# A change to a kernel

A Trainium2 kernel in raw Bass. Each change is traced through the code before it is run; then its result is given, and at the end why.

## The reference

~~~python
import numpy as np
import jax
import jax.numpy as jnp
def _softmax(x, axis=-1):
    return jax.nn.softmax(x, axis=axis)
def _gelu(x):
    return jax.nn.gelu(x, approximate=True)
def _silu(x):
    return jax.nn.silu(x)
def _sigmoid(x):
    return jax.nn.sigmoid(x)
def _layernorm(x, axis=-1, eps=1e-05):
    m = jnp.mean(x, axis=axis, keepdims=True)
    v = jnp.var(x, axis=axis, keepdims=True)
    return (x - m) / jnp.sqrt(v + eps)
def _scatter_add(tgt, idx, src, axis=0):
    return tgt.at[idx].add(src)
def _segment_sum(src, seg, n):
    return jax.ops.segment_sum(src, seg, n)
kernel_name = 'mk_adj_resnorm_d1_adj_r2_46f6d3'
def setup_inputs(seed: int=0):
    np.random.seed(seed)
    _w = jnp.asarray
    def _rec_inputs():
        import jax
        import jax.numpy as jnp
        _gk = jax.random.key(seed)
        x = -0.000929 + 1 * jax.random.normal(jax.random.fold_in(_gk, 1), (8192, 128), jnp.float32)
        _a = jax.random.bernoulli(jax.random.fold_in(_gk, 2), 0.000488281, (8192, 8192))
        _a = jnp.logical_or(_a, jnp.swapaxes(_a, -1, -2))
        _a = jnp.logical_or(_a, jnp.eye(8192, dtype=bool))
        _af = _a.astype(jnp.float32)
        _af = _af * jax.random.uniform(jax.random.fold_in(_gk, 3), (8192, 8192), jnp.float32, 0.05, 1)
        adj = _af
        return (x, adj)
    x, adj = _rec_inputs()
    def _L0_gnn_setup():
        import jax, jax.numpy as jnp
        import numpy as np
        N, IN_F, OUT_F = (4096, 128, 128)
        key = jax.random.key(seed)
        k1, k2, k3 = jax.random.split(key, 3)
        x = jax.random.normal(k1, (N, IN_F), dtype=jnp.float32)
        adj = jax.random.uniform(k2, (N, N), dtype=jnp.float32)
        limit = np.sqrt(6.0 / (IN_F + OUT_F)).astype(np.float32)
        weight = jax.random.uniform(k3, (IN_F, OUT_F), dtype=jnp.float32, minval=-limit, maxval=limit)
        return {'x': x, 'adj': adj, 'weight': weight}
    _L0_gnn_all = _L0_gnn_setup()
    _L0_gnn_in = {k: v for k, v in _L0_gnn_all.items() if k in ('weight',)}
    del _L0_gnn_all
    return {'x': x, 'adj': adj, 'L0_gnn_weight': _L0_gnn_in['weight']}
def reference(x, adj, L0_gnn_weight):
    import jax
    import jax.numpy as jnp
    def _L0_gnn_ref(x, adj, weight):
        import jax, jax.numpy as jnp
        import numpy as np
        N, IN_F, OUT_F = (4096, 128, 128)
        degree = jnp.sum(adj, axis=1)
        d_is = degree ** (-0.5)
        normalized_adj = d_is[:, None] * adj * d_is[None, :]
        support = x @ weight
        out = normalized_adj @ support
        return out
    x = _layernorm(x + _L0_gnn_ref(x, adj, L0_gnn_weight), axis=-1)
    return x
_drawn_inputs = setup_inputs
def setup_inputs(seed=0):
    import zlib
    import numpy as np
    out = dict(_drawn_inputs(seed))
    spreads = {}
    factors = {}
    for name, (base, spread) in spreads.items():
        noise = np.random.default_rng([zlib.crc32(name.encode()), seed]).standard_normal(out[name].shape)
        drawn = base * np.exp(spread * noise) if base else spread * noise
        out[name] = jnp.asarray(drawn.astype(out[name].dtype))
    for name, factor in factors.items():
        out[name] = (out[name] * factor).astype(out[name].dtype)
    return out
~~~

## The kernel

This version passes the check below. Parts that the changes do not touch are left out, as marked.

~~~python
from collections import deque
from contextlib import ExitStack
import concourse.bass as bass
from concourse import mybir
F32 = mybir.dt.float32
F32R = mybir.dt.float32r
ALU = mybir.AluOpType
ACT = mybir.ActivationFunctionType
AX_X = mybir.AxisListType.X
P = 128
N = 8192
F = 128
B = 4
C = B * P
S = N // C
H = 2
EPS = 1e-5
CELLS = 18
FAR_W = 4
NEAR = (5, 3, 3, 3, 2, 4, 3, 3, 2, 3, 1, 1, 1, 2, 1, 0)
RETIRED = 3
RETIRE_AT = (10, 11)
STREAM_LEAD = 3.5
KEPT_DUE, KEPT_STEP = 6, 0
PIECE_DUE, PIECE_STEP = 12, 1.1
TAIL = 2
PREPARE_AT = S - 1 - TAIL
EXTRA = 5
OPENING = 3
RESIDENT = (3, 7, 11, 13, 14, 15)
ROTATING = 2
RESULTS = 4
STORE_LAG = 8
X_LEAD = 10
XG = 4
FIRST_SPLIT = 5
SPLITS = {5: 4, 6: 3, 7: 5, 8: 6, 9: 8, 10: 9, 11: 9, 12: 8, 13: 14, 14: 13, 15: 8}
SPLIT_AT = {k: [2 + 14 * n // count for n in range(count)] for k, count in SPLITS.items()}
ACC_HALVES = 6
HALVES_FROM = [2 * n + 1 for n in range(ACC_HALVES)] + [12] * H * RETIRED
LAST = S - 1
BOTH = S - 2
def kept(r):
    return range(min(r, BOTH), min(S, r + NEAR[r] + 1))
def before(k):
    return k - 1 if k < LAST else BOTH - 1
def rows_of(k):
    there = [i for i in range(S - 1, -1, -1) if k in kept(i)]
    rest = [i for i in ((k + 1 + m) % S for m in range(S)) if i not in there]
    if k >= BOTH:
        return [i for i in range(S - 1, -1, -1) if BOTH in kept(i)] + [i for i in range(S) if BOTH not in kept(i)]
    held = [i for i in rest if i in RESIDENT]
    order = there + [i for i in rest if i not in RESIDENT]
    for n, i in enumerate(held[:-1 - TAIL]):
        order.insert(len(there) + 2 + 3 * n, i)
    return order + held[-1 - TAIL:]
ROWS = [rows_of(k) for k in range(S)]
PRODUCTS = [(k, pos) for k in range(BOTH) for pos in range(S)]
PRODUCTS += [(k, pos) for k in (BOTH, LAST) for pos in range(OPENING)]
PRODUCTS += [(k, pos) for pos in range(OPENING, S) for k in (BOTH, LAST)]
PRODUCT_AT = {product: n for n, product in enumerate(PRODUCTS)}
def is_kept(k, pos):
    return k in kept(ROWS[k][pos])
def is_split(k, pos):
    return k in SPLIT_AT and pos in SPLIT_AT[k]
def load_of(k, pos):
    return ("kept", ROWS[k][pos], k) if is_kept(k, pos) else ("stream", k, pos)
def is_resident(k, pos):
    return ROWS[k][pos] in RESIDENT
def is_summed(k, pos):
    return not is_kept(k, pos) and ROWS[k][pos] > k
def far_pieces(r):
    first = kept(r)[-1] + 1 + (EXTRA if r == 0 else 0)
    pieces, group = [], 0
    while first < S:
        blocks = next(w for w in (4, 2, 1) if first + w <= S)
        together = FAR_W // blocks
        pieces += [(first, blocks, b, together, group) for b in range(0, B, together)]
        first, group = first + blocks, group + 1
    return pieces
FAR = [far_pieces(r) for r in range(S)]
FAR_BEFORE = [sum(len(pieces) for pieces in FAR[:r]) for r in range(S + 1)]
PIECES = [(r, *piece) for r in range(S) for piece in FAR[r]]
SUMMED = [sum(piece[4] for piece in PIECES[:z]) for z in range(len(PIECES) + 1)]
GROUPS = [max([piece[4] + 1 for piece in pieces], default=0) for pieces in FAR]
def prepared_in(r):
    return min(r, BOTH) - 1
def due(load):
    kind, a, b = (*load, 0)[:3]
    if kind == "stream":
        return PRODUCT_AT[a, b] - STREAM_LEAD
    if kind == "kept":
        return S * prepared_in(a) + KEPT_DUE + KEPT_STEP * (b - a)
    if kind == "piece":
        r = PIECES[a][0]
        return S * (r - 1) + PIECE_DUE - PIECE_STEP * (FAR_BEFORE[r + 1] - a)
    if kind == "xs":
        return S * (a - 1) + (S // 2 if a < LAST else -0.5)
    if kind == "x":
        return PRODUCT_AT[LAST, B * a] - X_LEAD
    if kind == "store":
        return PRODUCT_AT[LAST, a] + STORE_LAG
def load_order():
    out = [("xs", 0)]
    chunks = [("kept", 0, j) for j in kept(0)] + [("extra", 0, kept(0)[-1] + 1 + n) for n in range(EXTRA)]
    pieces = [("piece", z) for z in range(FAR_BEFORE[1])]
    for n, load in enumerate(chunks):
        out += [load] + pieces[len(pieces) * n // len(chunks):len(pieces) * (n + 1) // len(chunks)]
    rest = [("stream", k, pos) for k, pos in PRODUCTS if not is_kept(k, pos)]
    rest += [("kept", r, j) for r in range(1, S) for j in kept(r)]
    rest += [("piece", z) for z in range(FAR_BEFORE[1], len(PIECES))]
    rest += [("xs", r) for r in range(1, S)] + [("x", g) for g in range(XG)] + [("store", p) for p in range(S)]
    out += sorted(rest, key=due)
    out.insert(out.index(("x", 0)) + 1, ("result",))
    return out
LOADS = load_order()
CELLED = [load for load in LOADS if load[0] not in ("xs", "store")]
def over(load):
    if load[0] == "stream":
        return PRODUCT_AT[load[1:]]
    if load[0] == "kept":
        return PRODUCT_AT[load[2], ROWS[load[2]].index(load[1])]
    if load[0] == "extra" or load[0] == "piece" and load[1] < FAR_BEFORE[1]:
        return -S + LOADS.index(load) / 2
    return due(load) + 2 if load[0] == "piece" else S * S
def cell_places():
    places, inside, retired = {}, [[] for _ in range(CELLS)], []
    for load in CELLED:
        free = sorted((over(cell[-1]) if cell else -2 * S, c) for c, cell in enumerate(inside) if c not in retired)
        if load == ("stream", *RETIRE_AT):
            retired += [c for _, c in free[:RETIRED]]
            free = free[RETIRED:]
        at = free[0][1]
        places[load] = (at, len(inside[at]), inside[at][-1] if inside[at] else None)
        inside[at].append(load)
    return places, [(c, inside[c][-1]) for c in retired]
CELL_AT, RETIRED_CELLS = cell_places()
def half_places():
    places, inside = {}, [None] * len(HALVES_FROM)
    for k, pos in PRODUCTS:
        for h in range(H if is_split(k, pos) else 0):
            free = [s for s in range(len(inside)) if HALVES_FROM[s] <= k]
            at = min(free, key=lambda s: places[inside[s]][0] if inside[s] else -1)
            places[k, pos, h] = (len(places), at, inside[at])
            inside[at] = (k, pos, h)
    return places
HALF_AT = half_places()
FOLDS = [(k, pos) for k, pos in PRODUCTS if not is_resident(k, pos) and k != BOTH]
FOLDS.append((S - 1, S))
FOLD_AT = {fold: n for n, fold in enumerate(FOLDS)}
BANK_USES = [("parts", 0)]
PREPARE_AFTER = {(r - 1, PREPARE_AT): r for r in range(1, LAST)}
PREPARE_AFTER[BOTH - 1, S - 1] = LAST
for step, at in PRODUCTS:
    if not is_resident(step, at) and step != LAST:
        BANK_USES.append(("fold", LAST if step == BOTH else step, at))
    if (step, at) in PREPARE_AFTER:
        BANK_USES.append(("parts", PREPARE_AFTER[step, at]))
BANK_USES.append(("fold", LAST, S))
BANK_USE = {use: n for n, use in enumerate(BANK_USES)}
COPIES = [pos for pos in range(S) if is_resident(LAST, pos)]
UNITS = [(p, 0, B) for p in range(LAST)] + [(LAST, 0, B // 2), (LAST, B // 2, B)]
assert not any(is_resident(k, LAST) or is_split(k, LAST) for k in (BOTH, LAST))
def plan():
    tasks = {}
    def task(name, engine, time, deps=(), rank=0.0, seen=0.15):
        tasks[name] = (engine, time, [dep for dep in deps if dep is not None], rank, seen)
        return name
    def freed(load):
        if load is None:
            return None
        return ("far", load[1]) if load[0] == "piece" else ("free", *load)
    queues = {"SP": [load for load in LOADS if load[0] != "result"], "PE": []}
    pe = queues["PE"]
    row_sums = [[] for _ in range(S)]
    highs, lows = [], []
    for load in LOADS:
        if load[0] == "xs":
            task(load, "SP", 0.25, [("scale", load[1] - 1)] if load[1] else [])
        if load[0] == "x":
            task(load, "SP", 1.0, [freed(CELL_AT[load][2])])
        if load[0] == "store":
            task(load, "SP", 0.25, [("norm", load[1])] + ([("norm", S)] if load[1] == LAST else []))
        if len(load) < 3:
            continue
        kind, a, b = load
        task(load, "SP", 1.0, [freed(CELL_AT[load][2])])
        if kind != "stream" or is_summed(a, b):
            row = ROWS[a][b] if kind == "stream" else a
            rank = 16.0 * prepared_in(row) + 10 + abs(b - a) * 0.3
            if kind == "stream":
                rank = 16.0 * a + b + 1.5
                if prepared_in(row) == a:
                    rank = min(rank, 16.0 * a + 12.5)
            task(("pair", *load), "DVE", 1.27, [load], rank, 0.0)
            task(("sum", *load), "DVE", 1.40, [("pair", *load)], -1e6)
            row_sums[row].append(("sum", *load))
        if kind == "extra":
            task(("free", *load), "none", 0.0, [("pair", *load)], 0, 0.0)
    for z, (r, _, blocks, _, together, _) in enumerate(PIECES):
        n = z - FAR_BEFORE[r]
        task(("piece", z), "SP", 1.0, [freed(CELL_AT["piece", z][2])])
        after = [("degree", r - 1)] if n == 0 and r > 0 else []
        after += [("far", z - 1)] if z else []
        task(("far", z), "ACT", together * (0.40 + 0.45 * blocks), [("piece", z)] + after,
             16.0 * (r - 1) + 11.0 * n / len(FAR[r]), 0.1)
    def bank_free(*use):
        if BANK_USE[use] < ROTATING:
            return []
        before = BANK_USES[BANK_USE[use] - ROTATING]
        return [("degree", before[1]) if before[0] == "parts" else before]
    def prepare(r):
        pe.append(task(("parts", r), "PE", 0.95, row_sums[r] + bank_free("parts", r)))
        task(("degree", r), "DVE", 0.35, [("parts", r)] + [("far", z) for z in
             range(FAR_BEFORE[r], FAR_BEFORE[r + 1])], -1000.0 + r)
        task(("power", r), "POOL", 1.5, [("degree", r)])
        two_before = [("half", BOTH - 1, S - 1, H - 1) if is_split(BOTH - 1, S - 1) else ("chunk", BOTH - 1, S - 1)]
        task(("scale", r), "ACT", 1.9 if r in SPLIT_AT else 1.3, [("power", r), ("xs", r)] +
             (two_before if r == LAST else []), -1000.0 + r, 0.2)
    def turn(u):
        p, first, end = UNITS[u]
        done = ("copy", p) if is_resident(LAST, p) else ("fold", LAST, u)
        pe.append(task(("turn", u), "PE", 0.27 * (end - first), [done] + ([("ln", u - 2)] if u >= 2 else [])))
    def layer_norm(u, at):
        p, first, end = UNITS[u]
        task(("ln", u), "DVE", 0.1 + 0.6 * (end - first), [("turn", u), ("x", p // B)] +
             ([("norm", p - 2)] if p >= 2 else []), at + 2.5)
        stored = [("store", p - RESULTS) if p >= RESULTS else freed(CELL_AT["result",][2])]
        task(("root", u), "POOL", 1.0, [("ln", u)])
        task(("shift", u), "DVE", 0.2, [("root", u)], at + 2.6)
        if u == S:
            task(("norm", u), "DVE", 0.5, [("shift", u)] + stored, at + 3)
        else:
            task(("norm", u), "ACT", 0.42 * (end - first), [("shift", u)] + stored, at + 3)
    prepare(0)
    unturned = []
    for k, pos in PRODUCTS[:-H]:
        load = ("kept", ROWS[k][pos], k) if is_kept(k, pos) else ("stream", k, pos)
        begin = [load, ("scale", k)]
        if not is_resident(k, pos) and k != LAST:
            begin += bank_free("fold", LAST if k == BOTH else k, pos)
        at = float(PRODUCT_AT[k, pos])
        if is_split(k, pos):
            for h in range(H):
                _, slot, used = HALF_AT[k, pos, h]
                if used:
                    empty = ("half", *used)
                elif slot < ACC_HALVES:
                    empty = ("parts", 2 * slot + 1)
                else:
                    empty = freed(RETIRED_CELLS[(slot - ACC_HALVES) // H][1])
                high, low = ("high", k, pos, h), ("low", k, pos, h)
                task(high, "ACT", 1.06, [load, empty] + highs[-1:], at - 2 + h * 0.1)
                summed = [("pair", *load)] if ("pair", *load) in tasks else []
                task(low, "DVE", 1.25, [high] + lows[-1:] + summed, at - 1.2 + h * 0.1)
                highs.append(high)
                lows.append(low)
                pe.append(task(("half", k, pos, h), "PE", 1.365, begin + [("low", k, pos, h)]))
                if h == 0 and pos == SPLIT_AT[k][0]:
                    task(("small", k), "DVE", 0.65, [("scale", k)], at - 2)
                    tasks["half", k, pos, h][2].append(("small", k))
            done = ("half", k, pos, H - 1)
        else:
# ... lines 264 to 287 left out
    waits, after, ready = {}, {name: [] for name in tasks}, {}
    for name, (engine, _, deps, _, _) in tasks.items():
        waits[name] = len(set(deps))
        ready.setdefault(engine, [])
        for dep in set(deps):
            after[dep].append(name)
        if not deps:
            ready[engine].append(name)
    order = {engine: [] for engine in ready}
    busy, events, now = set(), [], 0.0
    sent = deque()
    next_in = {engine: 0 for engine in queues}
    while True:
        for engine in ready:
            while ready[engine] and engine not in busy:
                if engine in queues:
                    at = next_in[engine]
                    name = queues[engine][at] if at < len(queues[engine]) else None
                    if name not in ready[engine]:
                        break
                    next_in[engine] += 1
                else:
                    name = min(ready[engine], key=lambda name: tasks[name][3])
                ready[engine].remove(name)
                order[engine].append(name)
                if engine == "SP":
                    sent.append((name, tasks[name][1]))
                elif engine == "none":
                    events.append((now, name, "seen"))
                else:
                    busy.add(engine)
                    events.append((now + tasks[name][1], name, "end"))
        if "DMA" not in busy and sent:
            name, size = sent.popleft()
            busy.add("DMA")
            events.append((now + size * 2.50, name, "moved"))
        if not events:
            break
        event = min(events, key=lambda event: event[0])
        events.remove(event)
        now, name, what = event
        if what == "moved":
            busy.remove("DMA")
            events.append((now + 2.0, name, "seen"))
        elif what == "end":
            busy.remove(tasks[name][0])
            events.append((now + tasks[name][4], name, "seen"))
        else:
            for other in after[name]:
                waits[other] -= 1
                if not waits[other]:
                    ready[tasks[other][0]].append(other)
    assert not any(waits.values())
    return order["DVE"], order["ACT"], now
VECTOR, SCALAR, _ = plan()
SUMS = [work[1:] for work in VECTOR if work[0] == "sum"]
SUM_AT = {load: n for n, load in enumerate(SUMS)}
def row_of(load):
    kind, a, b = load
    return ROWS[a][b] if kind == "stream" else a
FIRST_SUM = {}
LAST_SUM = {}
for summed in SUMS:
    FIRST_SUM.setdefault(row_of(summed), summed)
    LAST_SUM[row_of(summed)] = summed
def gnn_layernorm(nc, adj_t, adj_far, x_k, x_n, weight, out):
    with ExitStack() as ctx:
        def sb(name, shape, kind=F32):
            return ctx.enter_context(nc.sbuf_tensor(name, shape, kind))
        def psum(name, shape):
            return ctx.enter_context(nc.psum_tensor(name, shape, F32))
        def sem(name):
            return ctx.enter_context(nc.semaphore(name))
        with ExitStack() as same_place:
            cell_lo = [same_place.enter_context(nc.sbuf_tensor(f"cell_lo{i}", [P, B, C], F32R)) for i in range(CELLS)]
        cell = [sb(f"cell{i}", [P, B, C]) for i in range(CELLS)]
        out_acc = sb("out_acc", [P, S - len(RESIDENT), C])
        pair_sum = sb("pair_sum", [P, H, C])
        quad_sum = sb("quad_sum", [P, C])
        row_parts = sb("row_parts", [P, 2, C])
        scaled = sb("scaled", [P, 2, B, F])
        s_hi = sb("s_hi", [P, 2, B, F], F32R)
        s_lo = sb("s_lo", [P, 2, B, F], F32R)
        xs = sb("xs", [P, B, F])
        w_sb = sb("w_sb", [P, F])
        ones = sb("ones", [P, 1])
        minus_half = sb("minus_half", [P, B])
        far_parts = sb("far_parts", [P, B, max(GROUPS)])
        far_sum = sb("far_sum", [P, B])
        degree = sb("degree", [P, B])
        d_is = sb("d_is", [P, S, B])
        stats = sb("stats", [P, 2, B, 6])
        mean_var = sb("mean_var", [P, 2, B, 2])
        var_eps = sb("var_eps", [P, 2, B])
        rstd = sb("rstd", [P, 2, B])
        shift = sb("shift", [P, 2, B])
        row_acc_new = sb("row_acc_new", [P, 4, C])
        with nc.sbuf_tensor("row_acc_old", [P, 8, C], F32) as row_acc_old:
            with nc.sbuf_tensor("row_acc_mid", [P, 4, C], F32) as row_acc_mid:
                pass
        hi_acc = [sb(f"hi{s}", [P, H, C], F32R) for s in range(ACC_HALVES)]
        def hi(slot):
            if slot < ACC_HALVES:
                return hi_acc[slot][:, :, :]
            c, h = RETIRED_CELLS[(slot - ACC_HALVES) // H][0], (slot - ACC_HALVES) % H
            return cell_lo[c][:, h * H:h * H + H, :]
        def row_acc(r):
            if r < 8:
                return row_acc_old[:, r, :]
            return row_acc_mid[:, r - 8, :] if r < 12 else row_acc_new[:, r - 12, :]
        stage = row_acc_new[:, 0:2, :]
        y = row_acc_new[:, 2:4, :].rearrange("p a (b f) -> p a b f", b=B)
        result = cell[CELL_AT["result",][0]][:, :, :].rearrange("p a (b f) -> p a b f", b=B)
        def x_res(p):
            return cell[CELL_AT["x", p // B][0]][:, p % B, :].rearrange("p (b f) -> p b f", b=B)
        prod = psum("prod", [P, ROTATING, C])
        resident = psum("resident", [P, len(RESIDENT), C])
        def deg_ps(r):
            return prod[:, BANK_USE["parts", r] % ROTATING, 0:B]
        def turned(p):
            return resident[:, RESIDENT.index(ROWS[LAST][p % 2]), :].rearrange("p (b f) -> p b f", b=B)
        cell_loaded = [sem(f"cell_loaded{i}") for i in range(CELLS)]
        weight_loaded = sem("weight_loaded")
        xs_loaded = sem("xs_loaded")
        xres_loaded = [sem(f"xres_loaded{i}") for i in range(XG)]
        consts_ready = sem("consts_ready")
        chunk_multiplied = sem("chunk_multiplied")
# ... lines 415 to 426 left out
        s_lo_ready = sem("s_lo_ready")
        degree_parts_ready = sem("degree_parts_ready")
        degree_ready = sem("degree_ready")
        d_is_ready = sem("d_is_ready")
        scaled_ready = sem("scaled_ready")
        turned_ready = sem("turned_ready")
        y_ready = sem("y_ready")
        stats_ready = sem("stats_ready")
        mean_ready = sem("mean_ready")
        var_ready = sem("var_ready")
        rstd_ready = sem("rstd_ready")
        shift_ready = sem("shift_ready")
        result_ready = sem("result_ready")
        last_result_ready = sem("last_result_ready")
        stored = [sem(f"stored{i}") for i in range(RESULTS)]
        def multiplied(k, pos):
            return PRODUCT_AT[k, pos] + 1
        def wait_loaded(engine, load):
            at, turn_there, _ = CELL_AT[load]
            engine.wait_ge(cell_loaded[at], 16 * (turn_there + 1))
        def chunk_in(k, pos):
            return cell[CELL_AT[load_of(k, pos)][0]]
        def lo_in(k, pos):
            return cell_lo[CELL_AT[load_of(k, pos)][0]]
        def wait_cell_used(engine, load):
            kind, a, b = (*load, 0)[:3]
            if kind == "piece":
                engine.wait_ge(natural_summed, SUMMED[a + 1])
            if kind == "kept":
                engine.wait_ge(chunk_multiplied, multiplied(b, ROWS[b].index(a)))
            if kind == "stream":
                engine.wait_ge(chunk_multiplied, multiplied(a, b))
            if kind == "extra" or kind == "stream" and load in SUM_AT:
                engine.wait_ge(pair_done, SUM_AT[load] + 1)
        def wait_half_used(engine, k, pos, h):
            _, at, before = HALF_AT[k, pos, h]
            if before is None:
                if at < ACC_HALVES:
                    engine.wait_ge(row_parts_ready, 2 * at + 2)
                else:
                    wait_cell_used(engine, RETIRED_CELLS[(at - ACC_HALVES) // H][1])
            elif before[2] == H - 1:
                engine.wait_ge(chunk_multiplied, multiplied(before[0], before[1]))
            else:
                engine.wait_ge(half_multiplied, HALF_AT[before][0] // H + 1)
        block = ctx.enter_context(nc.Block())
        @block.sync
        def _(sp):
            sp.dma_start(w_sb[:, :], weight).then_inc(weight_loaded, 16)
            def load_xs(r):
                if r > 0:
                    sp.wait_ge(scaled_ready, B * r)
                sp.dma_start(xs[:, :, :], x_k[r]).then_inc(xs_loaded, 16)
            def begin_cell(load):
                at, _, before = CELL_AT[load]
                if before is not None:
                    wait_cell_used(sp, before)
                return cell[at][:, :, :], cell_loaded[at]
            def load_chunk(load):
                kind, a, b = load
                chunk, loaded = begin_cell(load)
                block_t = adj_t[a, ROWS[a][b]] if kind == "stream" else adj_t[b, a]
                sp.dma_start(chunk, block_t).then_inc(loaded, 16)
            def load_piece(z):
                piece, loaded = begin_cell(("piece", z))
                sp.dma_start(piece, adj_far[z]).then_inc(loaded, 16)
            def load_x_res(g):
                xs, _ = begin_cell(("x", g))
                sp.dma_start(xs, x_n[g]).then_inc(xres_loaded[g], 16)
            def store(p):
                if p < LAST:
                    sp.wait_ge(result_ready, B * (p + 1))
                    sp.dma_start(out[ROWS[LAST][p]], result[:, p % RESULTS, :, :])\
                        .then_inc(stored[p % RESULTS], 16)
                    return
                for _, first, end in UNITS[LAST:]:
                    if first == 0:
                        sp.wait_ge(result_ready, B * LAST + end)
                    else:
                        sp.wait_ge(last_result_ready, end - first)
                    sp.dma_start(out[ROWS[LAST][LAST], :, first:end, :], result[:, LAST % RESULTS, first:end, :])\
                        .then_inc(stored[LAST % RESULTS], 16)
            for load in LOADS:
                if load[0] == "xs":
                    load_xs(load[1])
                if load[0] == "x":
                    load_x_res(load[1])
                if load[0] == "store":
                    store(load[1])
                if load[0] == "piece":
                    load_piece(load[1])
                if load[0] in ("stream", "kept", "extra"):
                    load_chunk(load)
            for i in range(RESULTS):
                sp.wait_ge(stored[i], 16 * (S // RESULTS + (i == LAST % RESULTS)))
        @block.gpsimd
        def _(pool):
            nc.gpsimd.memset(ones[:, :], 1.0).then_inc(consts_ready, 1)
            nc.gpsimd.memset(minus_half[:, :], -0.5).then_inc(consts_ready, 1)
            pool.wait_ge(consts_ready, 2)
            for r in range(S):
                pool.wait_ge(degree_ready, r + 1)
                nc.gpsimd.tensor_tensor(d_is[:, r, :], degree[:, :], minus_half[:, :], ALU.pow)\
                    .then_inc(d_is_ready, 1)
            for u, (p, first, end) in enumerate(UNITS):
                pool.wait_ge(var_ready, u + 1)
                if p >= 2:
                    pool.wait_ge(result_ready, B * (p - 1))
                nc.gpsimd.tensor_tensor(rstd[:, p % 2, first:end], var_eps[:, p % 2, first:end],
                                        minus_half[:, first:end], ALU.pow).then_inc(rstd_ready, 1)
        @block.scalar
        def _(act):
            def sum_far_piece(z):
                r, _, blocks, first_b, together, group = PIECES[z]
                if z == FAR_BEFORE[r] and r > 0:
                    act.wait_ge(far_reduced, r)
                wait_loaded(act, ("piece", z))
                each = cell[CELL_AT["piece", z][0]][:, :, :].rearrange("p a c -> p (a c)")
                for n in range(together):
                    part = each[:, n * blocks * C:(n + 1) * blocks * C]
                    nc.scalar.activation(part, part, ACT.Copy,
                                         accum_out=far_parts[:, first_b + n, group:group + 1])\
                        .then_inc(natural_summed, 1)
            def scale_rows(r):
# ... lines 551 to 554 left out
                for b in range(B):
                    nc.scalar.activation(scaled[:, r % 2, b, :], xs[:, b, :], ACT.Copy,
                                         scale=d_is[:, r, b:b + 1]).then_inc(scaled_ready, 1)
                if not SPLITS.get(r):
                    return
                act.wait_ge(scaled_ready, B * (r + 1))
                nc.scalar.activation(s_hi[:, r % 2, :, :], scaled[:, r % 2, :, :], ACT.Copy)\
                    .then_inc(s_hi_ready, 1)
            def split_high(k, pos, h):
                chunk = chunk_in(k, pos)
                wait_loaded(act, load_of(k, pos))
                wait_half_used(act, k, pos, h)
                nc.scalar.activation(hi(HALF_AT[k, pos, h][1]),
                                     chunk[:, h * H:h * H + H, :], ACT.Copy).then_inc(hi_ready, 1)
            def copy_resident(p):
                act.wait_ge(chunk_multiplied, multiplied(LAST, p))
                if p >= 2:
                    act.wait_ge(turned_ready, p - 1)
                nc.scalar.activation(stage[:, p % 2, :],
                                     resident[:, RESIDENT.index(ROWS[LAST][p]), :], ACT.Copy)\
                    .then_inc(resident_copied, 1)
            def normalise(u):
                p, first, end = UNITS[u]
                act.wait_ge(shift_ready, u + 1)
                if p >= RESULTS:
                    act.wait_ge(stored[p % RESULTS], 16 * (p // RESULTS))
                else:
                    wait_cell_used(act, CELL_AT["result",][2])
                for b in range(first, end):
                    nc.scalar.activation(result[:, p % RESULTS, b, :], y[:, p % 2, b, :], ACT.Identity,
                                         scale=rstd[:, p % 2, b:b + 1],
                                         bias=shift[:, p % 2, b:b + 1]).then_inc(result_ready, 1)
# ... lines 587 to 598 left out
        def _(pe):
            def wait_bank(*use):
                if BANK_USE[use] < ROTATING:
                    return
                what, *before = BANK_USES[BANK_USE[use] - ROTATING]
                if what == "fold":
                    pe.wait_ge(chunk_folded, FOLD_AT[tuple(before)] + 1)
                if what == "parts":
                    pe.wait_ge(degree_ready, before[0] + 1)
            def prepare(r):
                if r == 0:
                    pe.wait_ge(consts_ready, 2)
                pe.wait_ge(row_parts_ready, r + 1)
                wait_bank("parts", r)
                for b in range(B):
                    ins = nc.tensor.matmul(deg_ps(r)[:, b:b + 1], row_parts[:, r % 2, b * P:(b + 1) * P],
                                           ones[:, :], start=True, stop=True)
                ins.then_inc(degree_parts_ready, 1)
            def turn(u):
                p, first, end = UNITS[u]
                if is_resident(LAST, p):
                    pe.wait_ge(resident_copied, COPIES.index(p) + 1)
                else:
                    pe.wait_ge(chunk_folded, FOLD_AT[LAST, u] + 1)
# ... lines 623 to 631 left out
            def turn_before():
                if unturned:
                    turn(unturned.pop())
            def multiply(k, pos, target, begin, end):
                chunk = chunk_in(k, pos)
                wait_loaded(pe, load_of(k, pos))
                for b in range(B):
                    if b == B // 2:
                        turn_before()
                    ins = nc.tensor.matmul(target, scaled[:, k % 2, b, :], chunk[:, b, :],
                                           start=begin and b == 0, stop=end and b == B - 1)
                ins.then_inc(chunk_multiplied, 1)
            def multiply_last(h):
                half = slice(h * C // H, (h + 1) * C // H)
                wait_bank("fold", LAST, LAST + h)
                for k in (BOTH, LAST):
                    wait_loaded(pe, load_of(k, LAST))
                    for b in range(B):
                        ins = nc.tensor.matmul(prod[:, BANK_USE["fold", LAST, LAST + h] % ROTATING, half],
                                               scaled[:, k % 2, b, :], chunk_in(k, LAST)[:, b, half],
                                               start=k == BOTH and b == 0, stop=k == LAST and b == B - 1)
                    if k == BOTH:
                        turn(LAST - 1 + h)
                ins.then_inc(chunk_multiplied, 1)
# ... lines 656 to 697 left out
        def _(dve):
            added = [0]
            waiting = []
            def add_row():
                if not waiting:
                    return
                n, r, last = waiting.pop()
                dve.wait_ge(quad_done, n + 1)
                if added[0]:
# ... lines 707 to 714 left out
            def sum_chunk(load):
# ... lines 716 to 732 left out
                if not first:
                    waiting.append((n, r, last))
                if last:
                    add_row()
            def fold(k, pos):
# ... lines 738 to 743 left out
                if pos < S:
                    dve.wait_ge(chunk_folded, FOLD_AT[before(k), ROWS[before(k)].index(i)] + 1)
                if k < LAST:
                    nc.vector.tensor_tensor(acc, prod[:, bank, :], acc, ALU.add).then_inc(chunk_folded, 1)
# ... lines 748 to 753 left out
            def split_low_scaled(k):
                dve.wait_ge(s_hi_ready, k - FIRST_SPLIT + 1)
                nc.vector.tensor_tensor(s_lo[:, k % 2, :, :], scaled[:, k % 2, :, :],
                                        s_hi[:, k % 2, :, :].bitcast(F32), ALU.subtract)\
                    .then_inc(s_lo_ready, 1)
            def split_low(k, pos, h):
                z, at, _ = HALF_AT[k, pos, h]
                chunk = chunk_in(k, pos)
                if is_summed(k, pos):
                    dve.wait_ge(pair_done, SUM_AT["stream", k, pos] + 1)
                dve.wait_ge(hi_ready, z + 1)
                nc.vector.tensor_tensor(lo_in(k, pos)[:, h * H:h * H + H, :], chunk[:, h * H:h * H + H, :],
                                        hi(at).bitcast(F32), ALU.subtract)\
                    .then_inc(lo_ready, 1)
# ... lines 768 to 782 left out
            def residual(u):
                p, first, end = UNITS[u]
                i, blocks = ROWS[LAST][p], range(first, end)
                dve.wait_ge(turned_ready, u + 1)
                dve.wait_ge(xres_loaded[p // B], 16)
                if p >= 2:
                    dve.wait_ge(result_ready, B * (p - 1))
                for b in blocks:
                    nc.vector.scalar_tensor_tensor(
                        out=y[:, p % 2, b, :], in0=turned(u)[:, b, :],
                        scalar=d_is[:, i, b:b + 1], in1=x_res(p)[:, b, :],
                        op0=ALU.mult, op1=ALU.add).then_inc(y_ready, 1)
                for b in blocks:
                    dve.wait_ge(y_ready, B * p + b + 1)
                    nc.vector.bn_stats(stats[:, p % 2, b, :], y[:, p % 2, b, :])\
                        .then_inc(stats_ready, 1)
                for b in blocks:
                    dve.wait_ge(stats_ready, B * p + b + 1)
                    nc.vector.bn_aggr(mean_var[:, p % 2, b, :], stats[:, p % 2, b, :])\
                        .then_inc(mean_ready, 1)
                dve.wait_ge(mean_ready, B * p + end)
                nc.vector.tensor_scalar(var_eps[:, p % 2, first:end], mean_var[:, p % 2, first:end, 1], EPS, None,
                                        ALU.add).then_inc(var_ready, 1)
            def shift_mean(u):
                p, first, end = UNITS[u]
                dve.wait_ge(rstd_ready, u + 1)
                nc.vector.scalar_tensor_tensor(
                    out=shift[:, p % 2, first:end], in0=mean_var[:, p % 2, first:end, 0], scalar=-1.0,
                    in1=rstd[:, p % 2, first:end], op0=ALU.mult, op1=ALU.mult).then_inc(shift_ready, 1)
            def normalise_last(u):
                p, first, end = UNITS[u]
                dve.wait_ge(shift_ready, u + 1)
                dve.wait_ge(stored[p % RESULTS], 16 * (p // RESULTS))
                for b in range(first, end):
                    nc.vector.tensor_scalar(result[:, p % RESULTS, b, :], y[:, p % 2, b, :],
                                            rstd[:, p % 2, b:b + 1], shift[:, p % 2, b:b + 1],
                                            ALU.mult, ALU.add).then_inc(last_result_ready, 1)
# ... lines 820 to 825 left out
                    split_low_scaled(*at)
                if what == "low":
                    split_low(*at)
                if what == "degree":
                    finish_degree(*at)
                if what == "ln":
                    residual(*at)
                if what == "shift":
                    shift_mean(*at)
                if what == "norm":
                    normalise_last(*at)
def kernel(x, adj, L0_gnn_weight):
    import numpy as np
    import concourse.bacc as bacc
    from concourse.bass_utils import run_bass_kernel_spmd
    x, adj = np.asarray(x), np.asarray(adj)
    blocks = adj.reshape(S, B, P, S, B, P)
    x_blocks = x.reshape(S, B, P, F)[ROWS[LAST]].reshape(XG, S // XG, B, P, F)
    arrays = {
        "adj_t": np.ascontiguousarray(blocks.transpose(3, 0, 5, 4, 1, 2)).reshape(S, S, P, B, C),
        "adj_far": np.stack([
            blocks[r, first_b:first_b + together, :, first:first + count].transpose(1, 0, 2, 3, 4).reshape(P, B, C)
            for r, first, count, first_b, together, _ in PIECES]),
        "x_k": np.ascontiguousarray(x.reshape(S, B, P, F).transpose(0, 2, 1, 3)),
        "x_n": np.ascontiguousarray(x_blocks.transpose(0, 3, 1, 2, 4)).reshape(XG, P, B, B * F),
        "weight": np.ascontiguousarray(L0_gnn_weight),
    }
    nc = bacc.Bacc("TRN2", target_bir_lowering=False, num_devices=1, dynamic_dma_scratch_size=1024)
    aps = {name: nc.dram_tensor(name, a.shape, F32, kind="ExternalInput").ap()
           for name, a in arrays.items()}
    out = nc.dram_tensor("out", (S, P, B, F), F32, kind="ExternalOutput").ap()
    gnn_layernorm(nc, out=out, **aps)
    got = run_bass_kernel_spmd(nc, [arrays], core_ids=[0]).results[0]["out"]
    return np.ascontiguousarray(got.transpose(0, 2, 1, 3)).reshape(N, F)
~~~

## The check

Each version is built for the chip and then run in the instruction-level simulator with its race detector on. The run must end, and the outputs must be finite and agree with the reference within bounds. A version can fail by a data race, a semaphore race, a deadlock, NaN or inf, wrong values, a read of memory that it has not written, or a refusal by the build. The simulator fills memory that was never written with NaN and refuses most reads of bytes that still belong to an earlier tile.

## Change 1, to the kernel above

~~~diff
--- before.py
+++ after.py
@@ -20,6 +20,8 @@
 NEAR = (5, 3, 3, 3, 2, 4, 3, 3, 2, 3, 1, 1, 1, 2, 1, 0)
 RETIRED = 3
 RETIRE_AT = (10, 11)
+PAIRED_UNTIL = 24
+PAIR_REACH = 6
 STREAM_LEAD = 3.5
 KEPT_DUE, KEPT_STEP = 6, 0
 PIECE_DUE, PIECE_STEP = 12, 1.1
@@ -113,8 +115,32 @@
     out += sorted(rest, key=due)
     out.insert(out.index(("x", 0)) + 1, ("result",))
     return out
-LOADS = load_order()
+def partner(load):
+    kind, a, b = (*load, 0, 0)[:3]
+    if kind == "stream" and b < S - 1 and not is_kept(a, b + 1):
+        return "stream", a, b + 1
+    if kind == "kept" and b + 1 in kept(a):
+        return "kept", a, b + 1
+    if kind == "piece" and a + 1 < len(PIECES) and PIECES[a + 1][0] == PIECES[a][0]:
+        return "piece", a + 1
+    return None
+def paired_order():
+    loads, out, second = load_order(), [], {}
+    while loads:
+        load = loads.pop(0)
+        out.append(load)
+        other = partner(load)
+        if other in loads[:PAIR_REACH] and (load[1] == 0 or due(load) < PAIRED_UNTIL):
+            second[load] = other
+            loads.remove(other)
+            out.append(other)
+    return out, second
+LOADS, SECOND = paired_order()
+FIRST = {other: load for load, other in SECOND.items()}
 CELLED = [load for load in LOADS if load[0] not in ("xs", "store")]
+LOADED = [load for load in CELLED if load[0] not in ("x", "result")]
+TWOS = [load for load in LOADED if load in SECOND]
+ONES = [load for load in LOADED if load not in SECOND and load not in FIRST]
 def over(load):
     if load[0] == "stream":
         return PRODUCT_AT[load[1:]]
@@ -125,14 +151,21 @@
     return due(load) + 2 if load[0] == "piece" else S * S
 def cell_places():
     places, inside, retired = {}, [[] for _ in range(CELLS)], []
+    turns = [0] * CELLS
     for load in CELLED:
-        free = sorted((over(cell[-1]) if cell else -2 * S, c) for c, cell in enumerate(inside) if c not in retired)
+        if load in FIRST:
+            continue
+        wide = 1 + (load in SECOND)
+        free = sorted((max(over(cell[-1]) if cell else -2 * S for cell in inside[c:c + wide]), c)
+                      for c in range(0, CELLS, wide) if not {c, c + wide - 1} & {*retired})
         if load == ("stream", *RETIRE_AT):
             retired += [c for _, c in free[:RETIRED]]
             free = free[RETIRED:]
         at = free[0][1]
-        places[load] = (at, len(inside[at]), inside[at][-1] if inside[at] else None)
-        inside[at].append(load)
+        turns[at] += load in LOADED
+        for one, there in ((load, at), (SECOND.get(load), at + 1))[:wide]:
+            places[one] = (there, (at, turns[at]), inside[there][-1] if inside[there] else None)
+            inside[there].append(one)
     return places, [(c, inside[c][-1]) for c in retired]
 CELL_AT, RETIRED_CELLS = cell_places()
 def half_places():
@@ -174,6 +207,9 @@
     pe = queues["PE"]
     row_sums = [[] for _ in range(S)]
     highs, lows = [], []
+    def bring(load):
+        size = 0.0 if load in FIRST else 1.955 if load in SECOND else 1.0
+        task(load, "SP", size, [freed(CELL_AT[one][2]) for one in (load, SECOND.get(load)) if one])
     for load in LOADS:
         if load[0] == "xs":
             task(load, "SP", 0.25, [("scale", load[1] - 1)] if load[1] else [])
@@ -184,7 +220,7 @@
         if len(load) < 3:
             continue
         kind, a, b = load
-        task(load, "SP", 1.0, [freed(CELL_AT[load][2])])
+        bring(load)
         if kind != "stream" or is_summed(a, b):
             row = ROWS[a][b] if kind == "stream" else a
             rank = 16.0 * prepared_in(row) + 10 + abs(b - a) * 0.3
@@ -199,7 +235,7 @@
             task(("free", *load), "none", 0.0, [("pair", *load)], 0, 0.0)
     for z, (r, _, blocks, _, together, _) in enumerate(PIECES):
         n = z - FAR_BEFORE[r]
-        task(("piece", z), "SP", 1.0, [freed(CELL_AT["piece", z][2])])
+        bring(("piece", z))
         after = [("degree", r - 1)] if n == 0 and r > 0 else []
         after += [("far", z - 1)] if z else []
         task(("far", z), "ACT", together * (0.40 + 0.45 * blocks), [("piece", z)] + after,
@@ -350,7 +386,7 @@
 for summed in SUMS:
     FIRST_SUM.setdefault(row_of(summed), summed)
     LAST_SUM[row_of(summed)] = summed
-def gnn_layernorm(nc, adj_t, adj_far, x_k, x_n, weight, out):
+def gnn_layernorm(nc, adj_one, adj_two, x_k, x_n, weight, out):
     with ExitStack() as ctx:
         def sb(name, shape, kind=F32):
             return ctx.enter_context(nc.sbuf_tensor(name, shape, kind))
@@ -358,6 +394,8 @@
             return ctx.enter_context(nc.psum_tensor(name, shape, F32))
         def sem(name):
             return ctx.enter_context(nc.semaphore(name))
+        with ExitStack() as same_place:
+            two = [same_place.enter_context(nc.sbuf_tensor(f"two{i}", [P, H, B, C], F32)) for i in range(CELLS // H)]
         with ExitStack() as same_place:
             cell_lo = [same_place.enter_context(nc.sbuf_tensor(f"cell_lo{i}", [P, B, C], F32R)) for i in range(CELLS)]
         cell = [sb(f"cell{i}", [P, B, C]) for i in range(CELLS)]
@@ -442,8 +480,8 @@
         def multiplied(k, pos):
             return PRODUCT_AT[k, pos] + 1
         def wait_loaded(engine, load):
-            at, turn_there, _ = CELL_AT[load]
-            engine.wait_ge(cell_loaded[at], 16 * (turn_there + 1))
+            at, turn_there = CELL_AT[load][1]
+            engine.wait_ge(cell_loaded[at], 16 * turn_there)
         def chunk_in(k, pos):
             return cell[CELL_AT[load_of(k, pos)][0]]
         def lo_in(k, pos):
@@ -481,18 +519,17 @@
                 at, _, before = CELL_AT[load]
                 if before is not None:
                     wait_cell_used(sp, before)
-                return cell[at][:, :, :], cell_loaded[at]
-            def load_chunk(load):
-                kind, a, b = load
-                chunk, loaded = begin_cell(load)
-                block_t = adj_t[a, ROWS[a][b]] if kind == "stream" else adj_t[b, a]
-                sp.dma_start(chunk, block_t).then_inc(loaded, 16)
-            def load_piece(z):
-                piece, loaded = begin_cell(("piece", z))
-                sp.dma_start(piece, adj_far[z]).then_inc(loaded, 16)
+                return at
+            def load_one(load):
+                at = begin_cell(load)
+                sp.dma_start(cell[at][:, :, :], adj_one[ONES.index(load)]).then_inc(cell_loaded[at], 16)
+            def load_two(load):
+                at = begin_cell(load)
+                begin_cell(SECOND[load])
+                sp.dma_start(two[at // H][:, :, :, :], adj_two[TWOS.index(load)]).then_inc(cell_loaded[at], 16)
             def load_x_res(g):
-                xs, _ = begin_cell(("x", g))
-                sp.dma_start(xs, x_n[g]).then_inc(xres_loaded[g], 16)
+                at = begin_cell(("x", g))
+                sp.dma_start(cell[at][:, :, :], x_n[g]).then_inc(xres_loaded[g], 16)
             def store(p):
                 if p < LAST:
                     sp.wait_ge(result_ready, B * (p + 1))
@@ -513,10 +550,10 @@
                     load_x_res(load[1])
                 if load[0] == "store":
                     store(load[1])
-                if load[0] == "piece":
-                    load_piece(load[1])
-                if load[0] in ("stream", "kept", "extra"):
-                    load_chunk(load)
+                if load in SECOND:
+                    load_two(load)
+                elif load in LOADED and load not in FIRST:
+                    load_one(load)
             for i in range(RESULTS):
                 sp.wait_ge(stored[i], 16 * (S // RESULTS + (i == LAST % RESULTS)))
         @block.gpsimd
@@ -841,11 +878,17 @@
     x, adj = np.asarray(x), np.asarray(adj)
     blocks = adj.reshape(S, B, P, S, B, P)
     x_blocks = x.reshape(S, B, P, F)[ROWS[LAST]].reshape(XG, S // XG, B, P, F)
+    columns = blocks.transpose(3, 0, 5, 4, 1, 2)
+    def brought(load):
+        kind, a, b = (*load, 0)[:3]
+        if kind == "piece":
+            r, first, count, first_b, together, _ = PIECES[a]
+            return blocks[r, first_b:first_b + together, :, first:first + count].transpose(1, 0, 2, 3, 4)\
+                .reshape(P, B, C)
+        return (columns[a, ROWS[a][b]] if kind == "stream" else columns[b, a]).reshape(P, B, C)
     arrays = {
-        "adj_t": np.ascontiguousarray(blocks.transpose(3, 0, 5, 4, 1, 2)).reshape(S, S, P, B, C),
-        "adj_far": np.stack([
-            blocks[r, first_b:first_b + together, :, first:first + count].transpose(1, 0, 2, 3, 4).reshape(P, B, C)
-            for r, first, count, first_b, together, _ in PIECES]),
+        "adj_one": np.stack([brought(load) for load in ONES]),
+        "adj_two": np.stack([np.stack([brought(load), brought(SECOND[load])], axis=1) for load in TWOS]),
         "x_k": np.ascontiguousarray(x.reshape(S, B, P, F).transpose(0, 2, 1, 3)),
         "x_n": np.ascontiguousarray(x_blocks.transpose(0, 3, 1, 2, 4)).reshape(XG, P, B, B * F),
         "weight": np.ascontiguousarray(L0_gnn_weight),
~~~

### Trace

1. The diff by hunk:
   - Constants: `PAIRED_UNTIL`, `PAIR_REACH`.
   - `partner` and `paired_order` move a load forward to follow its first. They define `LOADS`, `SECOND`, `FIRST`, `LOADED`, `TWOS` and `ONES`.
   - `cell_places` gives a pair two cells from an even index. Field 1 of a place becomes `(at, turns[at])`.
   - `plan` gains `bring`.
   - The kernel's arguments become `adj_one` and `adj_two`.
   - The tensors `two{i}` are allocated and released before `cell_lo`.
   - `wait_loaded` follows the pair's first cell.
   - `load_one` and `load_two` replace `load_chunk` and `load_piece`.
   - The host arrays are rebuilt.

2. Pairing, first trips. `far_pieces(0)` starts at 6 + 5 = 11. It gives four 4-block pieces and one 1-block piece, 5 in all.
   - There are 11 chunks, so the old order is xs0, k0, k1, k2, p0, k3, k4, p1, k5, e6, p2, e7, e8, p3, e9, e10, p4.
   - The new order is k0+k1, k2+k3, p0+p1, k4+k5, e6, p2+p3, e7, e8, e9, e10, p4.
   - The partner of p4 is piece 5, of row 1, so `PIECES[a + 1][0] == PIECES[a][0]` refuses it.
   - A second is removed from `loads`, so it cannot later become a first.
   - For `("result",)`, `partner` pads the tuple and returns None, so `load[1]` is not evaluated. `due` is reached only for stream, kept and piece, all of which it handles.

3. Cells for those trips. k0k1 take 0,1; k2k3 take 2,3; p0p1 take 4,5; k4k5 take 6,7; e6 takes 8. p2p3 then take 10,11, because the pair at 8 has an occupant. e7 takes 9, e8 12, e9 13, e10 14, p4 15. Streams (0,1) and (0,2) take 16,17, the last pair, so `two[8]` is in range of `CELLS // H` = 9.

4. Is `two[i]` really cells 2i and 2i+1? One cell is 4·512·4 = 8192 bytes per partition, and one `two` is 16384. Nine of these make 147456 bytes, equal to 18 cells. All three families are allocated from the same point, since the earlier two `ExitStack`s release before `cell` is made. The order `[P, H, B, C]` puts half 0 in the even cell. `np.stack([...], axis=1)` gives `[T, P, 2, B, C]`, so the first load lands in the even cell. SBUF use does not grow.

5. Could a wait on `cell_loaded` be met by the wrong DMA? For the first pair `turns[0]` becomes 1, so k0 and k1 both wait for `cell_loaded[0] >= 16`. One DMA gives 16 over both cells.
   - An even cell's occupant always increments its own semaphore, and the next load there waits `wait_cell_used(sp, before)` on a consumer that saw that count. Two DMAs on one even semaphore are therefore never in flight together.
   - After k0 is multiplied, a single may refill cell 0 and move the semaphore towards 32 while k1 still waits for 16. That 16 was complete before the refill was issued, so the later increments cannot satisfy it early.
   - An odd semaphore moves only for singles. A pair in between counts on the even one, and the next single waits on that pair's second. `x` loads leave `turns` alone and use `xres_loaded`.
   The Trainium skill says that only the full 16 means all data of a DMA has landed, and advises one semaphore per in-flight slot; both hold for `cell_loaded`.

6. Could a pair overwrite a live second cell? `load_two` calls `begin_cell(load)` and `begin_cell(SECOND[load])` before its `dma_start`. Each uses its own `before`, recorded from `inside[there][-1]`. For pieces 9 and 10 in cells 16,17 the occupants are streams (0,1) and (0,2), and `chunk_multiplied` is waited at 2 and 3, plus `pair_done` where summed. Both cells are protected.

7. Could moving loads forward make SP wait on itself? Continuing: streams 3,4 take cells 4,5 over row-0 pieces; pieces 5,6 take 10,11; streams 5,6 take 8,9; pieces 7,8 take 12,13; streams 7,8 take 14,15. All those old occupants are row-0 pieces or extras, whose row-0 consumers need only loads already issued.
   - Pieces 9,10 need products 1 and 2 of step 0, whose chunks and k0 precede them.
   - A middle trip in step 1 holds about 11 kept chunks, so free pairs are fewer. Pairing stops at `due(load) < 24`, around stream (1,11); later loads are singles under the old rule.
   - The whole sequence was not expanded here. `plan` gives each first both `freed` dependencies, keeps SP in `LOADS` order, and ends in `assert not any(waits.values())`. A cycle represented there would refuse the build, while DVE and ACT orders come from the completed simulation. No printed step yields a cycle.

8. Seconds in `plan`: a second has size 0.0 and is still a task, so `("far", z)` and `("pair", *load)` keep their dependencies. Its own `freed` dependency is also among the first's. `queues["SP"]` contains both in order.

9. Retirement: `("stream", 10, 11)` has due about 167, so it is single and `free` lists single cells. The test `not {c, c + wide - 1} & {*retired}` bars them later. `RETIRED_CELLS` still names each cell's final occupant, which `wait_half_used` waits for; an occupant that was a pair's second is covered by `chunk_multiplied` or `natural_summed`.

10. Contents: `brought` gives `columns[a, ROWS[a][b]]` for streams and `columns[b, a]` for kept and extra, the same indices `adj_t` used. `columns` has order (j, i, Pj, Bj, Bi, Pi), and `.reshape(P, B, C)` matches. Pieces use the former expression. `ONES.index(load)` and `TWOS.index(load)` follow the host stacking order. Shapes are `[P, B, C]` to a cell and `[P, 2, B, C]` to `two`, all F32, so the SP copy neither casts nor transposes.

11. Descriptors: a pair is 128 partitions of 16 KiB contiguous bytes, far below the skill's limit of 65,535 descriptors per engine.

12. Left out: `sum_chunk`, `multiply_split` and `add_row` are partly unseen. Printed users of field 1 of `CELL_AT` are confined to `wait_loaded`, which was changed with it; fields 0 and 2 keep their meaning.

13. Weighing: the riskiest new access is the 16 KiB write into two cells with one semaphore. It is closed by both `begin_cell` calls and by `CELL_AT[load][1]` naming the pair's even cell. The residual risk is a slot cycle in the unexpanded part of steps 0 and 1, which the assertion would expose at build. The forecast is a pass.

Verdict before the run: it passes the check (chance of passing: 87 in 100).

### Result

The version read memory that it had not written, or went out of bounds.

~~~text
RuntimeError: Attempt to read data for sbuf tensor cell0 (id: 33) accessed memory that's potentially conflicting with
  - two0 (line 398, 
~~~

## Trying a fix

The message is cut after `two0 (line 398, `. Line 398 is where `two{i}` is allocated. Its reader is `cell0`. `load_two` brings the first pair, k0 and k1, with one DMA written through `two[0]`, so the bytes of cells 0 and 1 belong to `two0`. The consumers then read through `chunk_in`, which returns `cell[0]`, a separate tensor at the same address. Step 4 proved equal addresses, but the simulator refuses bytes that another tensor wrote. The allocation of `two` apart from `cell` set this off, and every pair has the fault. A repair must give each load's write and all its reads one tensor. Making each cell a half of a lasting `two` covers chunks, pieces, `x_res` and `result` together. `cell_lo` may stay separate, since its bytes are written and read through itself.

~~~diff
--- before.py
+++ after.py
@@ -396,8 +396,7 @@
             return ctx.enter_context(nc.semaphore(name))
         with ExitStack() as same_place:
-            two = [same_place.enter_context(nc.sbuf_tensor(f"two{i}", [P, H, B, C], F32)) for i in range(CELLS // H)]
-        with ExitStack() as same_place:
             cell_lo = [same_place.enter_context(nc.sbuf_tensor(f"cell_lo{i}", [P, B, C], F32R)) for i in range(CELLS)]
-        cell = [sb(f"cell{i}", [P, B, C]) for i in range(CELLS)]
+        two = [sb(f"two{i}", [P, H, B, C]) for i in range(CELLS // H)]
+        cell = [two[i // H][:, i % H, :, :] for i in range(CELLS)]
         out_acc = sb("out_acc", [P, S - len(RESIDENT), C])
         pair_sum = sb("pair_sum", [P, H, C])
~~~

Cell data is now written and read through the same `two` tensor. Nine of 16384 bytes occupy the former 147456 bytes, so space and the overlay with `cell_lo` are unchanged. `row_acc_old`, read by rows while `hi_acc` takes other rows, suggests that ownership goes by bytes. Cells become access patterns; printed uses slice or rearrange them as `y` is sliced, while left-out uses likely do the same. A semaphore or slot fault hidden by the early stop remains possible, but a pass is likely. Chance of passing: 86 in 100.

The patched version passed the check.

The pass confirms that one lasting `two` serves pair writes, single writes and reads. The addresses, waits and DMAs are those of the failing version, so only the check is quieted; nothing is given up. It was not run on a chip. "The consumers then read through `chunk_in`" rests in part on left-out lines: `multiply` does so, but `sum_chunk` also reads k0 and k1 and its body is left out, so its access is a guess.

## Why change 1 failed

The deciding rule comes from the check's text: most reads are refused when the bytes still belong to an earlier tensor. Before the change, the printed DMAs into the cells and the printed reads of their chunks both used `cell`, so writer and reader agreed.

Likely only the checker objects. The Trainium skill says, under SBUF, that an operand is a start address with steps and counts, so a tensor's name does not reach the chip. By the arithmetic, each `two[i]` covers exactly cells 2i and 2i+1. Not run on a chip.

The trace in hindsight. Step 4 went wrong. It asked "Is `two[i]` really cells 2i and 2i+1?", found 16384 = 2 · 8192 bytes, and closed on that. It assumed that equal addresses make a write through `two` readable through `cell`. Release alone does not decide it: `cell_lo` is released too, but where the printed lines write and read its bytes they do so under its own name. Comparing the writer in `load_two` with `chunk_in` would have shown two tensors.

Step 13 repeated the gap: it called the 16 KiB write the riskiest access, but closed it only by waits and the semaphore index, which settle order and not ownership. The byte sums in step 4 and the cell numbers in step 3 recount correctly, and the pass of the patched version showed no second fault.

To carry over. When a change adds a second tensor over the same bytes so that one name writes and another reads, check under which tensor each write and read is made, besides address, size and waits. A view of one live tensor keeps them the same.
